# A change to a kernel

A Trainium2 kernel in raw Bass. Each change is traced through the code before it is run; then its result is given, and at the end why.

## The inputs

The reference program's inputs, by name, type and shape:

~~~text
x: float32 [8, 512, 256]
itok_B_0_7: int32 [8]
condB_tauraws: float32 [8]
cond_256: float32 [8, 64]
condB_bn2: float32 [8]
cond_1024: float32 [8, 256]
L0_cond_weight: float32 [8, 256, 256]
L0_cond_bias: float32 [8, 256]
L0_attn_Wq: float32 [256, 256]
L0_attn_Wk: float32 [256, 256]
L0_attn_Wv: float32 [256, 256]
L0_attn_Wo: float32 [256, 256]
L0_attn_G1: float32 [256, 16]
L0_attn_G2: float32 [16, 256]
L0_attn_gamma: float32 [256]
L0_attn_beta: float32 [256]
L0_attn_theta: float32 [16, 1, 16]
L0_cond2_tau_ctx: float32 []
L0_cond2_Wg: float32 [256, 512]
L0_cond2_bg: float32 [256]
L0_cond2_Wn1: float32 [64, 256]
L0_cond2_bn1: float32 [64]
L0_cond2_Wsoma: float32 [256, 256]
L0_cond2_bsoma: float32 [256]
L0_cond2_Wtemp: float32 [256, 256]
L0_cond2_btemp: float32 [256]
L0_cond2_Wout: float32 [256, 256]
L0_cond2_gamma: float32 [256]
L0_cond2_beta: float32 [256]
L0_ffn_w_gate: float32 [1024, 256]
L0_ffn_w_up: float32 [1024, 256]
L0_ffn_w_down: float32 [256, 1024]
~~~

## The kernel

This version passes the check below. Parts that the changes do not touch are left out, as marked.

~~~python
import concourse.bass as bass
from concourse import mybir
from contextlib import ExitStack
import numpy as np
NB, NT, CH = 8, 512, 256
NJ = 4
P = 128
NC, NU = NB * NJ, NB * 2
MAGIC = 12582912.0
WP = {}
_off = 0
for _n, _w in (("g1", 256), ("g2", 256), ("wo", 512), ("wg", 1024), ("wn1", 256), ("wsoma", 512), ("wtemp", 512),
# ... lines 13 to 25 left out
for _n, _w in (("ident", 128), ("mask", 128), ("diff", 32), ("low", 32), ("sub", 4), ("ncol", 4), ("tail", 1), ("pexp", 512)):
    CP[_n] = (_off, _off + _w)
    _off += _w
CPN = _off
PE_PERIOD = (
    ("mod", 1, -1), ("cond", 1, 1), ("ztr", 2, -5), ("gu", 2, -6), ("o", 2, 0), ("e", 2, 1), ("htr", 2, -7), ("ema", 2, -3),
    ("gtr", 2, -2), ("gtr", 2, -1), ("wo", 2, 0), ("gu", 2, -5), ("proj", 2, 2), ("dn", 2, -7), ("o", 2, 1), ("u", 1, -1),
    ("ttr", 1, -2), ("wo", 2, 1), ("temp", 1, -2), ("htr", 2, -6), ("proj", 2, 3), ("xtr", 2, 0), ("wout", 2, -4), ("wout", 2, -3),
    ("dn", 2, -6), ("qtr", 2, 2), ("xtr", 2, 1), ("ktr", 2, 2), ("ema", 2, -2), ("h1", 1, 0), ("soma", 1, 0), ("wsum", 1, 1),
    ("ktr", 2, 3), ("e", 2, 2), ("wg", 1, 0), ("qtr", 2, 3), ("ztr", 2, -4),
)
ACT_PERIOD = (
    ("blg", 1, -2), ("g", 2, -3), ("tk", 2, -5), ("fh", 2, -7), ("th", 2, 0), ("vg", 2, 0), ("ot", 2, -1), ("sin", 1, 0),
    ("tt", 1, -3), ("tp", 1, -3), ("th", 2, 1), ("hq", 2, -8), ("zc", 2, -6), ("tab", 1, 0), ("vg", 2, 1), ("zc", 2, -5),
    ("x1t", 2, -2), ("x1t", 2, -1), ("kT", 2, 0), ("qT", 2, 0), ("h1", 1, -1), ("tk", 2, -4), ("sm", 1, -1), ("kT", 2, 1),
    ("wgt", 1, -1), ("zq", 2, -6), ("qT", 2, 1), ("mt", 1, -1), ("tabs", 1, 0), ("yt", 1, 1), ("fh", 2, -6), ("zq", 2, -5),
    ("ot", 2, 0), ("hq", 2, -7), ("g", 2, -2),
)
DVE_PERIOD = (
    ("tab0", 1, 0), ("gt", 1, -2), ("ae", 1, -2), ("em", 2, -1), ("fr", 2, -8), ("og", 2, -2), ("fs", 2, -7), ("fin", 2, -9),
    ("sqk", 2, 0), ("on", 2, -2), ("fr", 2, -7), ("rq", 2, 0), ("og", 2, -1), ("tab1", 1, 0), ("ub", 1, -2), ("sg", 1, -3),
    ("rot", 1, 2), ("on", 2, -1), ("b4", 2, -4), ("sqk", 2, 1), ("rq", 2, 1), ("bn2", 1, -3), ("wred", 1, 0), ("fin", 2, -8),
    ("ctx", 1, -1), ("zn", 1, -3), ("quant", 1, 0), ("em", 2, 0), ("b4", 2, -3), ("tab2", 1, 0), ("fs", 2, -6), ("modv", 1, -1),
)
POOL_PERIOD = (
    ("xb", 2, -2), ("blend1", 1, -2), ("xb", 2, -1), ("rs", 2, -2), ("ml", 1, -2), ("hm", 2, -8), ("rk", 2, 0), ("x1", 2, -2),
# ... lines 52 to 58 stand in the diff
TAKES = {"gg": ("gg",), "wsum": ("wsum",), "cond": ("cond",), "proj": ("qk", "vg"), "qtr": ("qtr",), "ktr": ("ktr",),
         "e": ("e0", "e1", "e2", "e3"), "o": ("o",), "wo": ("wo",), "xtr": ("xtr",), "h1": ("h1",), "mod": ("mod",),
# ... lines 61 to 67 stand in the diff
        for job, a, b in period:
            n = a * k + b
            limit = LIMITS.get(job, a * NU)
            if 0 <= n < limit:
                yield job, n
class Once:
    def __init__(self, e):
        self.e, self.high = e, {}
    def wait_ge(self, sem, value):
        if value > self.high.get(sem, 0):
            self.high[sem] = value
            self.e.wait_ge(sem, value)
def build(nc, x, xT, condW, ids, wpack, wqkv, bpack, cpack, ffnw, out):
    f32, bf16, i32 = mybir.dt.float32, mybir.dt.bfloat16, mybir.dt.int32
    ALU = mybir.AluOpType
    ACT = mybir.ActivationFunctionType
    AX = mybir.AxisListType.X
    ctx = ExitStack()
    with ctx:
        def sb(name, shape, dt=f32):
            return ctx.enter_context(nc.sbuf_tensor(name, shape, dt))
        def sems(engine, names):
            return {n: ctx.enter_context(nc.semaphore(engine + "_" + n)) for n in names.split()}
        W = sb("W", [P, WPN])
        B = sb("B", [P, BPN])
# ... lines 93 to 96 left out
        CS = sb("CS", [P, NJ, 512])
        L32 = sb("L32", [P, 2, 32])
        UBL = sb("UBL", [P, CH])
        END = sb("END", [P, 8])
        ENDS = sb("ENDS", [P, 4, 8])
        LA = sb("LA", [P, 16])
# ... lines 103 to 107 left out
        WS = sb("WS", [P, 8])
        X = sb("X", [P, NJ, CH])
# ... lines 110 to 126 left out
        X1 = sb("X1", [P, 3, NJ, CH])
        X1T = sb("X1T", [P, 2, 2, NT])
        CT = sb("CT", [P, 2, NT])
        WGT = sb("WGT", [P, 2, NT])
        H1 = sb("H1", [65, NT])
        MT = sb("MT", [P, 32])
        MOD = sb("MOD", [P, 2, 2, 8])
        AE = sb("AE", [P, 2, 2, 32])
        MODT = sb("MODT", [P, 2, 16])
        ML = sb("ML", [P, 2, 8, 2, 32])
        G = sb("G", [P, 2, NJ, CH])
        UB = sb("UB", [P, 2, CH])
        B4 = sb("B4", [P, 2, 2, NJ, CH])
        TK = sb("TK", [P, 2, CH])
        TT = sb("TT", [P, 2, NT])
        SM = sb("SM", [P, 2, NT])
        TP = sb("TP", [P, 2, NT])
        BN2 = sb("BN2", [P, 4, 6])
        MV2 = sb("MV2", [P, 4, 2])
        RS2 = sb("RS2", [P, 4, 2])
        ZN = sb("ZN", [P, 4, CH])
        AM = sb("AM", [P, 8, 5])
        ZQ = sb("ZQ", [P, 4, CH], bf16)
        FT = sb("FT", [P, 2, 4])
        FH = sb("FH", [P, 1024])
        HP = sb("HP", [P, 2, 1024])
        X1S = X1[:, 1:3, :, :].rearrange("p a b c -> p (a b c)")
        STG = HP[:, :, :].rearrange("p a b -> p (a b)")
# ... lines 155 to 167 stand in the diff
        place = {key: i for i, key in enumerate(order)}
        taken_out = {
            "gg": lambda n: (a["wgc"], 1), "wsum": lambda n: (v["ws1"], n + 1), "cond": lambda n: (a["yt"], n + 1), "qk": lambda n: (v["sqk"], n + 1),
            "vg": lambda n: (a["vg"], n + 1), "qtr": lambda n: (a["qT"], n + 1), "ktr": lambda n: (a["kT"], n + 1),
            "e0": lambda n: (v["em"], 4 * n + 1), "e1": lambda n: (v["em"], 4 * n + 2),
            "e2": lambda n: (v["em"], 4 * n + 3), "e3": lambda n: (v["em"], 4 * n + 4),
            "o": lambda n: (a["ot"], n + 1), "wo": lambda n: (v["og"], n + 1), "xtr": lambda n: (a["x1t"], n + 1),
            "h1": lambda n: (a["h1"], n + 1), "mod": lambda n: (a["mt"], n + 1), "wg": lambda n: (a["wgt"], n + 1),
            "soma": lambda n: (a["sm"], n + 1), "gtr": lambda n: (a["g"], n + 1), "u": lambda n: (v["ub"], n + 1),
            "ema": lambda n: (a["tk"], n + 1), "ttr": lambda n: (a["tt"], n + 1),
            "temp": lambda n: (a["tp"], n + 1), "wout": lambda n: (a["zc"], n + 1), "ztr": lambda n: (a["zq"], n + 1),
            "g0": lambda n: (v["fs"], 2 * n + 1), "p0": lambda n: (v["hp"], 2 * n + 1),
            "g1": lambda n: (v["fs"], 2 * n + 2), "p1": lambda n: (v["hp"], 2 * n + 2),
            "t0": lambda n: (a["hq"], 2 * n + 1), "t1": lambda n: (a["hq"], 2 * n + 2), "dn": lambda n: (v["fin"], n + 1),
        }
        def bank(what, n):
            return banks[place[what, n] % RING]
        def emptied(what, n):
            i = place[what, n] - RING
            return taken_out[order[i][0]](order[i][1]) if i >= 0 else (v["fin"], 0)
        def w_(n):
            return W[:, WP[n][0]:WP[n][1]]
        def b_(n):
            return B[:, BP[n][0]:BP[n][1]]
        def c_(n):
# ... lines 193 to 196 left out
        BL = B4[:, 1, :, :, :].rearrange("p i s c -> p (i s c)")
        bl = BL.rearrange("p (d c) -> p d c", d=8)
        blc = BL.rearrange("p (d c) -> p c d", d=8)
        BLG = W[:, 0:512].rearrange("p (i c) -> p i c", i=2)
        MX = FH[:, 256:512]
# ... lines 202 to 204 left out
        c1, c2 = 6.28125, 0.0019350051879882812
        c3 = TWO_PI - c1 - c2
        FSTG = (X1S, STG, STG)
        def vheads(s):
            q = V[:, s, :]
            return bass.AP(q.tensor, q.offset, [list(q.ap[0]), [64, 8], [48, 2], [1, 16]])
        def vgroup(s, i):
            q = V[:, s, 128 * i:128 * i + 1]
            return bass.AP(q.tensor, q.offset, [list(q.ap[0]), [64, 2], [48, 2], [1, 16]])
        def states(c):
            return 3 * (c // 4) + min(c % 4 + 1, 3)
        block = ctx.enter_context(nc.Block())
        @block.sync
        def _(e0):
            e = Once(e0)
            def load(b):
                e.wait_ge(d["ids"], 16)
                e.wait_ge(a["yt"], 2 * b)
                r = e0.value_load(IDS[0:1, b:b + 1], min_val=0, max_val=NB - 1)
                e0.dma_start(CW[:, :], condW[bass.ds(r, 1), :, :].rearrange("a p n -> (a p) n")).then_inc(d["cw"], 16)
                e0.dma_start(XT[:, :, :], xT[b]).then_inc(d["xt"], 16)
            def xin(c):
                b, j = c // 4, c % 4
                e.wait_ge(g["x1"], c - 3)
# ... lines 229 to 256 stand in the diff
                if n == 2:
                    e.wait_ge(v["fw"], 2)
                e0.dma_start(FSTG[n][:, :], ffnw[n]).then_inc(d[f"ff{n}"], 16)
            e0.dma_start(IDS[:, :], ids).then_inc(d["ids"], 16)
            load(0)
            e0.dma_start(W[:, 0:512], wpack[:, 0:512]).then_inc(d["g12"], 16)
            e0.dma_start(WQ[:, :, 0:768], wqkv).then_inc(d["wq"], 16)
            e0.dma_start(W[:, 512:], wpack[:, 512:]).then_inc(d["wpk"], 16)
            e0.dma_start(B[:, BP["ga"][0]:], bpack[BP["ga"][0]:BPN].partition_broadcast(P)).then_inc(d["bgb"], 16)
            e0.dma_start(BL[:, :], bpack[BLEND].partition_broadcast(P)).then_inc(d["blb"], 16)
            for job, n in jobs(SP_PERIOD):
                if job == "load":
                    if n and n % 2 == 0:
                        load(n // 2)
                elif job == "xin":
                    xin(n)
                elif job == "st":
                    st(n)
                elif job == "ffw":
# ... lines 276 to 287 stand in the diff
            def mm(o, l, r, start=True, stop=True):
                return e0.matmul(o, l, r, start=start, stop=stop, skip_group_check=True)
            def tr(o, i):
                return e0.transpose(o, i, ident)
            def gg(n):
                e.wait_ge(d["g12"], 16)
                g1, g2 = w_("g1")[0:16, :], w_("g2")[0:16, :]
                bk = bank("gg", 0)
                for k in range(2):
                    m = mm(bk[:, k * 256:(k + 1) * 256], g1[:, k * P:(k + 1) * P], g2)
                m.then_inc(t["gg"], 1)
            def cond(u):
                b, tok = u // 2, slice(u % 2 * CH, u % 2 * CH + CH)
                e.wait_ge(d["cw"], 16 * (b + 1))
                e.wait_ge(d["xt"], 16 * (b + 1))
                e.wait_ge(*emptied("cond", u))
                bk = bank("cond", u)
                for o in range(2):
                    for h in range(2):
                        m = mm(bk[:, o * CH:(o + 1) * CH], CW[:, h * 256 + o * P:h * 256 + (o + 1) * P], XT[:, h, tok], h == 0, h == 1)
                m.then_inc(t["cond"], 1)
            def proj(c):
                cols = slice(c % 4 * P, (c % 4 + 1) * P)
                e.wait_ge(a["yt"], c // 2 + 1)
                e.wait_ge(d["wq"], 16)
# ... lines 313 to 319 left out
            def qtr(c):
                e.wait_ge(d["cpk"], 16)
                e.wait_ge(v["rq"], c + 1)
# ... lines 323 to 332 left out
            def energies(c):
# ... lines 334 to 343 left out
                if j < NJ - 1:
                    e.wait_ge(a["vg"], c + 1)
                    if c:
                        e.wait_ge(v["ss"], states(c - 1))
# ... lines 348 to 350 left out
            def outs(c):
                j, s = c % 4, c % 2
                e.wait_ge(v["em"], 4 * (c + 1))
                e.wait_ge(a["vg"], c + 1)
                if j:
                    e.wait_ge(v["ss"], states(c - 1))
# ... lines 357 to 377 left out
            def xtr(c):
                e.wait_ge(g["x1"], c + 1)
                e.wait_ge(*emptied("xtr", c))
                for i in range(2):
                    m = tr(bank("xtr", c)[:, i * P:(i + 1) * P], X1[:, c // 4 % 3, c % 4, i * P:(i + 1) * P])
                m.then_inc(t["xtr"], 1)
            def h1(u):
                k, tok = u // 2 % 2, slice(u % 2 * CH, u % 2 * CH + CH)
                e.wait_ge(a["x1t"], 2 * u + 2)
                e.wait_ge(*emptied("h1", u))
                wn1 = w_("wn1").rearrange("p (k n) -> p k n", k=2)
                for h in range(2):
                    m = mm(bank("h1", u)[:, 0:CH], wn1[:, h, :], X1T[:, k, h, tok], h == 0, h == 1)
                m.then_inc(t["h1"], 1)
# ... lines 392 to 400 left out
            def mod(u):
                e.wait_ge(a["h1"], u + 1)
                e.wait_ge(*emptied("mod", u))
                e.wait_ge(v["h1"], 1)
# ... lines 405 to 424 left out
            def ends(u):
# ... lines 426 to 429 left out
                for q in range(2):
                    j = 2 * i + q
                    m = mm(bank("u", u)[32 * j:32 * j + 32, 0:256], AE[:, i, q, :], G[:, b % 2, j, :])
                m.then_inc(t["u"], 1)
            def ema(c):
# ... lines 435 to 437 left out
                e.wait_ge(v["px"], 1)
                e.wait_ge(*emptied("ema", c))
                bk = bank("ema", c)
                for i in range(2):
                    for q in range(4):
                        mm(bk[32 * q:32 * q + 32, 0:256], ML[:, u % 2, 2 * q + s, i, :], B4[:, s, i, q, :], i == 0, False)
                e.wait_ge(v["ub"], u + 1)
                mm(bk[:, 0:256], PX[:, j * P:(j + 1) * P], UB[:, c // 4 % 2, :], False, True).then_inc(t["ema"], 1)
# ... lines 446 to 475 left out
            def gu(c):
                e.wait_ge(a["zq"], c + 1)
                e.wait_ge(v["fw"], 2)
# ... lines 479 to 493 left out
            def dn(c):
                e.wait_ge(a["hq"], 2 * c + 2)
                e.wait_ge(v["fw"], 3)
# ... lines 497 to 501 left out
            def wsum(n):
                e.wait_ge(v["wsm"], n + 1)
                e.wait_ge(g["one"], 1)
                e.wait_ge(*emptied("wsum", n))
                mm(bank("wsum", n)[:, 0:1], ONES[:, :].to_broadcast([P, P]), WS[:, n:n + 1]).then_inc(t["wsum"], 1)
            does = {"gg": gg, "cond": cond, "proj": proj, "qtr": qtr, "ktr": ktr, "e": energies, "o": outs, "wo": wo, "xtr": xtr,
                    "h1": h1, "soma": soma, "mod": mod, "wg": wg, "gtr": gtr, "u": ends, "ema": ema, "ttr": ttr, "temp": temp,
                    "wout": wout, "ztr": ztr, "gu": gu, "htr": htr, "dn": dn, "wsum": wsum}
            for job, n in jobs(PE_PERIOD, [("gg", 0)]):
                does[job](n)
        @block.scalar
        def _(e0):
# ... lines 514 to 516 left out
            def sin(n):
                for cs, red in ((0, RED), (1, RED2)):
                    e.wait_ge(v["red"], cs + 1)
                    dst = CS[:, :, :].rearrange("p j (h c d) -> p j h c d", h=16, c=2)[:, :, :, cs, :]
                    m = af(dst, red.rearrange("p (j h d) -> p j h d", j=NJ, h=16), ACT.Sin)
                m.then_inc(a["sin"], 1)
            def tab(n):
                e.wait_ge(v["p1"], 1)
                p1, p2 = FH[:, 0:16], FH[:, 16:32]
                af(p2, p1, ACT.Exp, scale=-1.0).then_inc(a["p2"], 1)
                e.wait_ge(a["p2"], 1)
                af(p1, p2, ACT.Ln, bias=1.0).then_inc(a["sp"], 1)
                e.wait_ge(g["ex"], 1)
                af(bl, bl, ACT.Exp).then_inc(a["ex"], 1)
            def tabs(n):
                e.wait_ge(v["la"], 1)
                e.wait_ge(d["cpk"], 16)
                af(ALC[:, :], LA[:, 8:9], ACT.Exp)
                for i in range(2):
                    af(L32[:, i, :], c_("diff"), ACT.Exp, scale=LA[:, 10 + i:11 + i])
                af(END[:, :], LA[:, 0:8], ACT.Exp, scale=c_("tail"))
                af(FH[:, 512:1024], PX, ACT.Exp, scale=LA[:, 9:10]).then_inc(a["tab"], 1)
            def blg(n):
                e.wait_ge(g["bl"], 1)
                for r in range(4):
                    af(BLG[32 * r:32 * r + 32, :, :], bl[32 * r:32 * r + 32, 2 * r:2 * r + 2, :], ACT.Copy).then_inc(a["blg"], 1)
# ... lines 543 to 549 left out
            def th(c):
                e.wait_ge(t["proj"], 2 * c + 1)
                e.wait_ge(v["rq"], c - 1)
                e.wait_ge(g["rk"], c - 1)
                af(TH[:, c % 2, :], bank("qk", c)[:, :], ACT.Tanh, scale=0.5).then_inc(a["th"], 1)
            def vg(c):
                e.wait_ge(t["proj"], 2 * c + 2)
                e.wait_ge(v["og"], c - 2)
# ... lines 558 to 579 left out
            def h1(u):
                e.wait_ge(t["h1"], u + 1)
                e.wait_ge(t["mod"], u - 1)
                af(H1[0:64, u % 2 * CH:u % 2 * CH + CH], bank("h1", u)[0:64, 0:CH], ACT.Gelu, bias=w_("bn1")[0:64, :]).then_inc(a["h1"], 1)
            def mt(u):
                m = slice(16 * (u % 2), 16 * (u % 2) + 16)
                e.wait_ge(t["mod"], u + 1)
                e.wait_ge(v["modv"], u - 1)
                af(MT[:, m], bank("mod", u)[:, m], ACT.Tanh, scale=0.5).then_inc(a["mt"], 1)
            def wgt(u):
                tok = slice(u % 2 * CH, u % 2 * CH + CH)
                e.wait_ge(t["wg"], u + 1)
                e.wait_ge(v["hb"], 1)
                e.wait_ge(t["gtr"], 2 * u - 2)
                for o in range(2):
                    m = af(WGT[:, o, tok], bank("wg", u)[:, o * CH:(o + 1) * CH], ACT.Tanh, bias=HB[:, o:o + 1], scale=0.5)
                m.then_inc(a["wgt"], 1)
            def sm(u):
                tok = slice(u % 2 * CH, u % 2 * CH + CH)
                e.wait_ge(t["soma"], u + 1)
                e.wait_ge(v["sg"], u - 1)
                for o in range(2):
                    m = af(SM[:, o, tok], bank("soma", u)[:, o * CH:(o + 1) * CH], ACT.Gelu, bias=w_("bsoma")[:, o:o + 1])
                m.then_inc(a["sm"], 1)
            def gg(c):
# ... lines 605 to 611 stand in the diff
                e.wait_ge(t["ttr"], c // 2)
                af(TK[:, c % 2, :], bank("ema", c)[:, 0:256], ACT.Copy).then_inc(a["tk"], 1)
            def tt(u):
                e.wait_ge(t["ttr"], u + 1)
                e.wait_ge(t["temp"], u - 1)
                af(TT[:, :, u % 2 * CH:u % 2 * CH + CH], bank("ttr", u)[:, :].rearrange("p (k n) -> p k n", k=2), ACT.Copy).then_inc(a["tt"], 1)
            def tp(u):
                tok = slice(u % 2 * CH, u % 2 * CH + CH)
                e.wait_ge(t["temp"], u + 1)
                e.wait_ge(v["hb"], 1)
                e.wait_ge(t["wout"], 2 * u - 2)
                for o in range(2):
                    m = af(TP[:, o, tok], bank("temp", u)[:, o * CH:(o + 1) * CH], ACT.Tanh, bias=HB[:, 4 + o:5 + o], scale=0.5)
                m.then_inc(a["tp"], 1)
            def zc(c):
                e.wait_ge(t["wout"], c + 1)
                e.wait_ge(t["ztr"], c - 3)
                af(ZN[:, c % 4, :], bank("wout", c)[:, 0:256], ACT.Copy).then_inc(a["zc"], 1)
            def zq(c):
                e.wait_ge(t["ztr"], c + 1)
                e.wait_ge(t["gu"], 2 * (c - 3))
                af(ZQ[:, c % 4, :], bank("ztr", c)[:, 0:256], ACT.Copy, bias=-MAGIC).then_inc(a["zq"], 1)
            def fh(c):
                for n in range(2):
                    e.wait_ge(t["gu"], 2 * c + n + 1)
# ... lines 637 to 648 left out
            does = {"sin": sin, "tab": tab, "tabs": tabs, "yt": yt, "th": th, "vg": vg, "qT": qT, "kT": kT, "ot": ot, "x1t": x1t, "h1": h1, "mt": mt,
                    "wgt": wgt, "sm": sm, "g": gg, "tk": tk, "tt": tt, "blg": blg, "tp": tp, "zc": zc, "zq": zq, "fh": fh, "hq": hq}
            for job, n in jobs(ACT_PERIOD):
                does[job](n)
        @block.vector
        def _(e0):
# ... lines 655 to 657 left out
            def ts(o, x, s1, op0, s2=None, op1=None):
                return e0.tensor_scalar(o, x, s1, None, op0) if op1 is None else e0.tensor_scalar(o, x, s1, s2, op0, op1)
            def stt(o, x, s, y, op0, op1):
                return e0.scalar_tensor_tensor(o, x, s, y, op0, op1)
            def red(o, x, op, absolute=False):
                return e0.tensor_reduce(o, x, AX, op, apply_absolute_value=absolute)
            def rot(n):
                e.wait_ge(d["thb"], 16)
                e.wait_ge(d["cpk"], 16)
                for j in range(NJ):
                    m = ts(ANG[:, j * 256:(j + 1) * 256], b_("theta"), c_("ncol")[:, j:j + 1], ALU.mult)
                m.then_inc(v["rot"], 1)
                e.wait_ge(v["rot"], 1)
                for cs, r, off in ((0, RED, 0.25), (1, RED2, 0.0)):
                    k = 1 + 6 * cs
                    ts(RND, ANG, 1.0 / TWO_PI, ALU.mult, off, ALU.add).then_inc(v["rot"], 1)
                    e.wait_ge(v["rot"], k + 1)
                    ts(RND, RND, MAGIC, ALU.add, MAGIC, ALU.subtract).then_inc(v["rot"], 1)
                    e.wait_ge(v["rot"], k + 2)
                    stt(r, RND, -c1, ANG, ALU.mult, ALU.add).then_inc(v["rot"], 1)
                    e.wait_ge(v["rot"], k + 3)
                    stt(r, RND, -c2, r, ALU.mult, ALU.add).then_inc(v["rot"], 1)
                    e.wait_ge(v["rot"], k + 4)
                    stt(r, RND, -c3, r, ALU.mult, ALU.add).then_inc(v["rot"], 1)
                    e.wait_ge(v["rot"], k + 5)
                    ts(r, r, off * TWO_PI, ALU.add, 3.1415925, ALU.min).then_inc(v["rot"], 1)
                    e.wait_ge(v["rot"], k + 6)
                    ts(r, r, -3.1415925, ALU.max).then_inc(v["red"], 1)
# ... lines 686 to 696 stand in the diff
            def tab1(n):
                e.wait_ge(a["sp"], 1)
                stt(LA[:, :], LA[:, :], 0.0, FH[:, 0:16], ALU.max, ALU.add).then_inc(v["la3"], 1)
                e.wait_ge(v["la3"], 1)
# ... lines 701 to 709 stand in the diff
                stt(PX, PX, 1.0, FH[:, 512:1024], ALU.min, ALU.mult).then_inc(v["px"], 1)
            def wred(n):
                e.wait_ge(d[f"ff{n}"], 16)
                red(WS[:, n:n + 1], FSTG[n][:, :], ALU.add, True).then_inc(v["wsm"], 1)
            def quant(n):
                s = FSTG[n]
                e.wait_ge(t["wsum"], n + 1)
                ts(WS[:, n:n + 1], bank("wsum", n)[:, 0:1], 1.0 / 262144, ALU.mult, 1e-5, ALU.max).then_inc(v["ws1"], 1)
# ... lines 718 to 727 stand in the diff
                    ts(WS[:, 7:8], WS[:, 0:1], 0.5, ALU.mult).then_inc(v["wsx"], 1)
            def sqk(c):
                e.wait_ge(a["th"], c + 1)
                s = TH[:, c % 2, :]
                stt(s, s, 1.0, bank("qk", c)[:, :], ALU.add, ALU.mult).then_inc(v["sqk"], 1)
            def rq(c):
                e.wait_ge(v["sqk"], c + 1)
                e.wait_ge(a["sin"], 1)
                e.wait_ge(t["qtr"], c - 1)
                q = TH[:, c % 2, 0:256].rearrange("p (h d) -> p h d", h=16)
                tt(QP[:, c % 2, :].rearrange("p (h c d) -> p h c d", h=16, c=2), q.unsqueeze(2).to_broadcast([P, 16, 2, 16]),
                   CS[:, c % 4, :].rearrange("p (h c d) -> p h c d", h=16, c=2), ALU.mult).then_inc(v["rq"], 1)
            def em(c):
                e.wait_ge(t["e"], c + 1)
                e.wait_ge(t["o"], c)
                for i in range(4):
                    tt(EB[:, i, :, :], bank(f"e{i}", c)[:, :].rearrange("p (g n) -> p g n", g=4),
                       mask.unsqueeze(1).to_broadcast([P, 4, P]), ALU.mult).then_inc(v["em"], 1)
                if c % 4 < NJ - 1:
                    e.wait_ge(t["smm"], states(c))
                    tt(SS[:, c % 2, :].rearrange("p (i a n) -> p i a n", i=4, a=4), SB[:, 0:256].rearrange("p (i a n) -> p i a n", i=4, a=4),
                       c_("sub").unsqueeze(1).unsqueeze(3).to_broadcast([P, 4, 4, 16]), ALU.mult).then_inc(v["ss"], 1)
            def og(c):
                s = c % 2
                e.wait_ge(t["wo"], c + 1)
                e.wait_ge(g["x1"], c - 1)
                stt(OG[:, s, :], TG[:, c % 3, :], 1.0, bank("wo", c)[:, 0:256], ALU.add, ALU.mult).then_inc(v["og"], 1)
                e.wait_ge(v["og"], c + 1)
                e0.bn_stats(BN[:, s, :], OG[:, s, :]).then_inc(v["bn"], 1)
                e.wait_ge(v["bn"], c + 1)
                e0.bn_aggr(MV[:, s, :], BN[:, s, :]).then_inc(v["mv"], 1)
            def on(c):
                s = c % 2
                e.wait_ge(g["rs"], c + 1)
                ts(OG[:, s, :], OG[:, s, :], MV[:, s, 0:1], ALU.subtract, RS[:, s, 1:2], ALU.mult).then_inc(v["on"], 1)
            def scan(u):
                k, i, tok = u // 2 % 2, u % 2, slice(u % 2 * CH, u % 2 * CH + CH)
                e.wait_ge(a["x1t"], 2 * u + 2)
                e.wait_ge(t["wg"], u - 1)
                e.wait_ge(a["tab"], 1)
                for h in range(2):
                    if i:
                        e.wait_ge(v["ctx"], 2 * u)
                    e0.tensor_tensor_scan(CT[:, h, tok], ALC[:, 0:1].to_broadcast([P, CH]), X1T[:, k, h, tok],
                                          CT[:, h, CH - 1:CH] if i else 0.0, ALU.mult, ALU.add).then_inc(v["ctx"], 1)
# ... lines 773 to 779 stand in the diff
                e.wait_ge(v["modv"], u + 1)
                e.wait_ge(v["px"], 1)
                e.wait_ge(t["u"], u - 1)
                tt(AE[:, i, :, :].rearrange("p j (s d) -> p j s d", s=4), MOD[:, i, :, :].unsqueeze(2).to_broadcast([P, 2, 4, 8]),
                   ENDS[:, :, :].unsqueeze(1).to_broadcast([P, 2, 4, 8]), ALU.mult).then_inc(v["ae"], 1)
            def gt(u):
                k, tok = u // 2 % 2, slice(u % 2 * CH, u % 2 * CH + CH)
                e.wait_ge(a["wgt"], u + 1)
                stt(WGT[:, :, tok], WGT[:, :, tok], 1.0, X1T[:, k, :, tok], ALU.add, ALU.mult).then_inc(v["gt"], 1)
# ... lines 789 to 801 stand in the diff
            def sg(u):
                tok = slice(u % 2 * CH, u % 2 * CH + CH)
                e.wait_ge(a["tp"], u + 1)
                e.wait_ge(a["sm"], u + 1)
                stt(TP[:, :, tok], TP[:, :, tok], 1.0, SM[:, :, tok], ALU.add, ALU.mult).then_inc(v["sg"], 1)
            def bn2(u):
                for c in (2 * u, 2 * u + 1):
                    e.wait_ge(a["zc"], c + 1)
                    e0.bn_stats(BN2[:, c % 4, :], ZN[:, c % 4, :]).then_inc(v["bn2"], 1)
                for c in (2 * u, 2 * u + 1):
                    e.wait_ge(v["bn2"], c + 1)
                    e0.bn_aggr(MV2[:, c % 4, :], BN2[:, c % 4, :]).then_inc(v["mv2"], 1)
            def zn(u):
                pair = [(c, ZN[:, c % 4, :], AM[:, c % 8, :]) for c in (2 * u, 2 * u + 1)]
                for c, z, m in pair:
                    e.wait_ge(g["rs2"], c + 1)
                    ts(z, z, MV2[:, c % 4, 0:1], ALU.subtract, RS2[:, c % 4, 1:2], ALU.mult).then_inc(v["z1"], 1)
                for c, z, m in pair:
                    e.wait_ge(v["z1"], c + 1)
                    tt(z, z, b_("gc"), ALU.mult).then_inc(v["z2"], 1)
                for c, z, m in pair:
                    e.wait_ge(v["z2"], c + 1)
                    tt(z, z, b_("bc"), ALU.add).then_inc(v["z3"], 1)
                for c, z, m in pair:
                    e.wait_ge(v["z3"], c + 1)
                    red(m[:, 0:1], z, ALU.max, True).then_inc(v["z4"], 1)
                for c, z, m in pair:
                    e.wait_ge(v["z4"], c + 1)
                    ts(m[:, 1:2], m[:, 0:1], 1e-5, ALU.max, 1.0 / 127, ALU.mult).then_inc(v["z5"], 1)
                for c, z, m in pair:
                    e.wait_ge(v["z5"], c + 1)
                    e0.reciprocal(m[:, 2:3], m[:, 1:2]).then_inc(v["z6"], 1)
                e.wait_ge(v["wsx"], 1)
                for c, z, m in pair:
                    tt(m[:, 4:5], m[:, 1:2], WS[:, 7:8], ALU.mult).then_inc(v["f0"], 1)
                for c, z, m in pair:
                    e.wait_ge(v["z6"], c + 1)
                    ts(z, z, m[:, 2:3], ALU.mult, MAGIC, ALU.add).then_inc(v["zm"], 1)
                for c, z, m in pair:
                    stt(m[:, 3:4], m[:, 1:2], m[:, 1:2], WS[:, 6:7], ALU.mult, ALU.mult).then_inc(v["r1"], 1)
            def fs(c):
                s = c % 2
                e.wait_ge(v["fw"], 3)
                for n in range(2):
                    cols = slice(n * 512, (n + 1) * 512)
                    e.wait_ge(a["fh"], 2 * c + n + 1)
                    stt(FH[:, cols], FH[:, cols], 1.0, bank(f"g{n}", c)[:, :], ALU.add, ALU.mult).then_inc(v["fs"], 1)
# ... lines 849 to 851 left out
            def fr(c):
# ... lines 853 to 856 left out
                red(f[:, 0:1], HP[:, s, :], ALU.max, True).then_inc(v["r2"], 1)
                e.wait_ge(v["r2"], c + 1)
                e.wait_ge(v["r1"], c + 1)
                ts(f[:, 1:2], f[:, 0:1], m[:, 3:4], ALU.mult, 1e-5, ALU.max).then_inc(v["r3"], 1)
                e.wait_ge(v["r3"], c + 1)
                e0.reciprocal(f[:, 2:3], f[:, 1:2]).then_inc(v["r4"], 1)
                ts(f[:, 3:4], f[:, 1:2], WS[:, 2:3], ALU.mult, 1.0 / 127, ALU.mult)
                e.wait_ge(v["r4"], c + 1)
                ts(f[:, 2:3], f[:, 2:3], m[:, 3:4], ALU.mult, 127.0, ALU.mult).then_inc(v["fq"], 1)
            def fin(c):
                e.wait_ge(t["dn"], c + 1)
                e.wait_ge(v["fq"], c + 1)
                r = X1[:, c // 4 % 3, c % 4, :]
                stt(r, bank("dn", c)[:, 0:256], FT[:, c % 2, 3:4], r, ALU.mult, ALU.add).then_inc(v["fin"], 1)
            e0.memset(H1[64:65, :], 1.0).then_inc(v["h1"], 1)
            e0.memset(EPS[:, 0:1], 64e-5)
            e0.memset(EPS[:, 1:2], 4e-5)
            e0.memset(EPS[:, 2:3], -0.5).then_inc(v["eps"], 1)
            e.wait_ge(d["cpk"], 16)
            e0.tensor_copy(IDB[:, :], ident).then_inc(v["idb"], 1)
            does = {"rot": rot, "tab0": tab0, "tab1": tab1, "tab2": tab2, "wred": wred, "quant": quant, "sqk": sqk, "rq": rq, "em": em, "og": og,
                    "on": on, "ctx": scan, "modv": modv, "ae": ae, "gt": gt, "ub": ub, "b4": b4, "sg": sg, "bn2": bn2, "zn": zn, "fs": fs, "fr": fr, "fin": fin}
            for job, n in jobs(DVE_PERIOD):
                does[job](n)
        @block.gpsimd
        def _(e0):
            e = Once(e0)
            def tt(o, x, y, op):
                return e0.tensor_tensor(o, x, y, op)
            def rk(c):
                e.wait_ge(v["sqk"], c + 1)
                e.wait_ge(a["sin"], 1)
                e.wait_ge(t["o"], c - 1)
                k = TH[:, c % 2, 256:512].rearrange("p (h d) -> p h d", h=16)
                tt(KP[:, c % 2, :].rearrange("p (h c d) -> p h c d", h=16, c=2), k.unsqueeze(2).to_broadcast([P, 16, 2, 16]),
                   CS[:, c % 4, :].rearrange("p (h c d) -> p h c d", h=16, c=2), ALU.mult).then_inc(g["rk"], 1)
            def xb(c):
                j = c % 4
                e.wait_ge(d[f"x{j}"], 16 * (c // 4 + 1))
                e.wait_ge(d["bgb"], 16)
                tt(X[:, j, :], X[:, j, :], b_("ba"), ALU.add).then_inc(g["xb"], 1)
            def rs(c):
                s = c % 2
                e.wait_ge(v["mv"], c + 1)
                e.wait_ge(v["eps"], 1)
                e.wait_ge(v["on"], c - 1)
                e0.tensor_scalar(RS[:, s, 0:1], MV[:, s, 1:2], EPS[:, 0:1], None, ALU.add).then_inc(g["rs0"], 1)
                e.wait_ge(g["rs0"], c + 1)
                tt(RS[:, s, 1:2], RS[:, s, 0:1], EPS[:, 2:3], ALU.pow).then_inc(g["rs"], 1)
            def x1(c):
                b, j, s = c // 4, c % 4, c % 2
                e.wait_ge(v["on"], c + 1)
# ... lines 909 to 915 stand in the diff
            def rs2(c):
                s = c % 4
                e.wait_ge(v["mv2"], c + 1)
                e.wait_ge(v["z1"], c - 3)
                e0.tensor_scalar(RS2[:, s, 0:1], MV2[:, s, 1:2], EPS[:, 1:2], None, ALU.add).then_inc(g["rt0"], 1)
                e.wait_ge(g["rt0"], c + 1)
                tt(RS2[:, s, 1:2], RS2[:, s, 0:1], EPS[:, 2:3], ALU.pow).then_inc(g["rs2"], 1)
            def hm(c):
                s = c % 2
                e.wait_ge(v["fq"], c + 1)
                e0.tensor_scalar(HP[:, s, :], HP[:, s, :], FT[:, s, 2:3], MAGIC, ALU.mult, ALU.add).then_inc(g["hx"], 1)
                e.wait_ge(g["hx"], c + 1)
                e.wait_ge(t["htr"], 2 * c)
# ... lines 929 to 935 stand in the diff
                   MODT[:, s, :].rearrange("p (q i) -> p q i", q=8).unsqueeze(3).to_broadcast([P, 8, 2, 32]), ALU.mult).then_inc(g["ml"], 1)
            def blend0(n):
# ... lines 938 to 944 stand in the diff
            e0.memset(V[:, :, :], 0.0).then_inc(g["v0"], 1)
            does = {"rk": rk, "xb": xb, "rs": rs, "x1": x1, "rs2": rs2, "hm": hm, "blend0": blend0, "blend1": blend1, "ml": ml}
            for job, n in jobs(POOL_PERIOD):
                does[job](n)
def _cols(a, k):
    a = np.asarray(a)
    return np.ascontiguousarray(a.reshape(k, P, -1).transpose(1, 0, 2).reshape(P, -1))
def _pad(a):
    a = np.asarray(a)
    o = np.zeros((P, a.shape[1]), a.dtype)
    o[:a.shape[0]] = a
    return o
def _wide(a):
    o = np.zeros((a.shape[0], P), a.dtype)
    o[:, :a.shape[1]] = a
    return o
def _constants():
    p, f = np.arange(P)[:, None], np.arange(P)[None, :]
    tok = np.arange(512)[None, :]
    parts = {
        "ident": np.eye(P), "mask": (f >= p) * 1.0, "diff": np.maximum(f[:, :32] - p % 32, 0), "low": (f[:, :32] >= p % 32) * 1.0,
        "sub": (p // 32 == f[:, :4]) * 1.0,
        "ncol": p + 128 * np.arange(4)[None, :], "tail": 31 - p % 32, "pexp": np.maximum(tok - 32 * (p // 8) - 31, 0),
    }
    return np.concatenate([np.asarray(parts[n], np.float32) for n in CP], axis=1)
def kernel(**inputs):
# ... lines 971 to 1003 left out
    args = [nc.dram_tensor(n, v.shape, _mybir.dt.from_np(v.dtype), kind="ExternalInput").ap() for n, v in arrays.items()]
    o = nc.dram_tensor("out", (8, 4, P, 256), _mybir.dt.float32, kind="ExternalOutput").ap()
# ... lines 1006 to 1008 left out
~~~

## The check

Each version is built for the chip and then run in the instruction-level simulator with its race detector on. The run must end, and the outputs must be finite and agree with the reference within bounds. A version can fail by a data race, a semaphore race, a deadlock, NaN or inf, wrong values, a read of memory that it has not written, or a refusal by the build. The simulator fills memory that was never written with NaN and refuses most reads of bytes that still belong to an earlier tile.

## Change 1, to the kernel above

~~~diff
--- before.py
+++ after.py
@@ -52,7 +52,7 @@
     ("rs", 2, -1), ("x1", 2, -1), ("hm", 2, -7), ("rk", 2, 1), ("rs2", 2, -6), ("blend0", 1, 2), ("rs2", 2, -5),
 )
 SP_PERIOD = (
-    ("ubl", 1, 0), ("st", 2, -11), ("xin", 2, 5), ("modt", 1, 0), ("load", 1, 3), ("st", 2, -10), ("ffw", 1, 3), ("g4", 1, 0),
+    ("uw", 1, 0), ("ubl", 1, 0), ("st", 2, -11), ("xin", 2, 5), ("mw", 1, 0), ("mr", 1, 0), ("load", 1, 3), ("st", 2, -10), ("ffw", 1, 3), ("gw", 2, 0), ("gw", 2, 1), ("gr", 2, 0), ("gr", 2, 1),
     ("xin", 2, 6),
 )
 PERIODS = range(-3, NU + 6)
@@ -61,7 +61,7 @@
          "wg": ("wg",), "soma": ("soma",), "gtr": ("gtr",), "u": ("u",), "ema": ("ema",), "ttr": ("ttr",), "temp": ("temp",), "wout": ("wout",),
          "ztr": ("ztr",), "gu": ("g0", "p0", "g1", "p1"), "htr": ("t0", "t1"), "dn": ("dn",)}
 RING = 7
-LIMITS = {"sin": 1, "blg": 1, "rot": 1, "tab": 1, "tabs": 1, "tab0": 1, "tab1": 1, "tab2": 1, "blend0": 1, "blend1": 1, "ubl": 1, "wred": 3, "wsum": 3, "quant": 3, "ffw": 3}
+LIMITS = {"sin": 1, "blg": 1, "rot": 1, "tab": 1, "tabs": 1, "tab0": 1, "tab1": 1, "tab2": 1, "blend0": 1, "blend1": 1, "uw": 1, "ubl": 1, "wred": 3, "wsum": 3, "quant": 3, "ffw": 3}
 def jobs(period, first=()):
     yield from first
     for k in PERIODS:
@@ -155,13 +155,16 @@
         HM = sb("HM", [P, 1024], bf16)
         IDB = sb("IDB", [P, P], bf16)
         HQ = sb("HQ", [P, 2, 1024], bf16)
+        GS = nc.dram_tensor("g_rows", (2, 32, NJ, CH), f32, kind="Internal").ap()
+        MS = nc.dram_tensor("mod_rows", (2, 2, NJ, 32, 4, 2), f32, kind="Internal").ap()
+        US = nc.dram_tensor("blend_rows", (8, CH), f32, kind="Internal").ap()
         banks = [ctx.enter_context(nc.psum_tensor(f"ps{i}", [P, 512], f32)) for i in range(8)]
         SB = banks[7]
         d = sems("dma", "ids cpk thb g12 wq wpk bgb blb ubl xt cw" + "".join(f" ff{i}" for i in range(3))
-                 + "".join(f" x{j}" for j in range(NJ)) + "".join(f" st{i}" for i in range(12)) + " mt0 mt1 g4")
+                 + "".join(f" x{j}" for j in range(NJ)) + "".join(f" st{i}" for i in range(6)) + " uw mw0 mw1 mr0 mr1 gw0 gw1 gr0 gr1")
         t = sems("pe", "gg wsum cond proj qtr ktr e smm o wo xtr h1 mod wg soma gtr u ema ttr temp wout ztr gu htr dn")
         a = sems("act", "wgc sin p2 sp tab ex yt th vg qT kT ot x1t h1 mt wgt sm g tk tt tp zc blg zq fh hq")
-        v = sems("dve", "h1 idb eps rot red hb la0 la1 p1 la3 la px mx mx1 mx2 wsm ws1 ws2 wq1 wq2 fw wsx sqk rq em ss og bn mv "
+        v = sems("dve", "h1 idb eps rot red hb la1 p1 la3 la px mx wsm ws1 ws2 wq fw wsx sqk rq em ss og bn mv "
                  "on ctx modv ae gt ub b4 sg bn2 mv2 z1 z2 z3 z4 z5 z6 zm f0 fs hp r1 r2 r3 r4 fq fin")
         g = sems("pool", "one ub0 v0 ex bl ml xb rk rs0 rs xg x1 rt0 rs2 hx hm")
         order = [(what, n) for job, n in jobs(PE_PERIOD, [("gg", 0)]) for what in TAKES.get(job, ())]
@@ -229,28 +232,37 @@
                 e0.dma_start(X[:, j, :], x[b, :, j, :]).then_inc(d[f"x{j}"], 16)
             def st(c):
                 e.wait_ge(v["fin"], c + 1)
-                e0.dma_start(out[c // 4, c % 4], X1[:, c // 4 % 3, c % 4, :]).then_inc(d[f"st{c % 12}"], 16)
+                e0.dma_start(out[c // 4, c % 4], X1[:, c // 4 % 3, c % 4, :]).then_inc(d[f"st{c // 2 % 6}"], 16)
+            def uw(n):
+                e.wait_ge(g["bl"], 1)
+                e0.dma_start(US, BL[0:1, :].rearrange("p (d c) -> p d c", d=8)).then_inc(d["uw"], 16)
             def ubl(n):
-                e.wait_ge(g["bl"], 1)
-                for j in range(16):
-                    e0.dma_start(UBL[8 * j:8 * j + 8, :], BL[0:1, :].rearrange("p (d c) -> p d c", d=8)).then_inc(d["ubl"], 16)
-            def g4(u):
-                j = 2 * (u % 2)
-                e.wait_ge(a["g"], 2 * u + 2)
-                e.wait_ge(t["ema"], 2 * u)
+                e.wait_ge(d["uw"], 16)
+                e0.dma_start(UBL[:, :], US.unsqueeze(0).to_broadcast([16, 8, CH])).then_inc(d["ubl"], 16)
+            def gw(c):
+                s = c % 2
+                e.wait_ge(a["g"], c + 1)
+                e.wait_ge(d[f"gr{s}"], 16 * (c // 2))
+                e0.dma_start(GS[s].rearrange("i q c -> q i c"), G[:, c // 4 % 2, c % 4, :]).then_inc(d[f"gw{s}"], 16)
+            def gr(c):
+                s = c % 2
+                e.wait_ge(t["ema"], c - 1)
                 e.wait_ge(a["blg"], 4)
-                e.wait_ge(d["ubl"], 256)
-                for sub in range(4):
-                    for r in range(4):
-                        e0.dma_start(B4[32 * r:32 * r + 32, :, 0, sub, :], G[32 * sub:32 * sub + 32, u // 2 % 2, j:j + 2, :]).then_inc(d["g4"], 16)
-            def modt(u):
+                e.wait_ge(d["ubl"], 16)
+                e.wait_ge(d[f"gw{s}"], 16 * (c // 2 + 1))
+                e0.dma_start(B4[:, s, 0, :, :].rearrange("p q c -> p (q c)"), GS[s].rearrange("i q c -> i (q c)").unsqueeze(0).to_broadcast([4, 32, NJ * CH])).then_inc(d[f"gr{s}"], 16)
+            def mw(u):
                 s = u % 2
                 e.wait_ge(v["modv"], u + 1)
+                e.wait_ge(d[f"mr{s}"], 64 * (u // 2))
+                e0.dma_start(MS[s].rearrange("j q i r n -> (q i) j (r n)"), MOD[:, s, :, :]).then_inc(d[f"mw{s}"], 16)
+            def mr(u):
+                s = u % 2
                 e.wait_ge(g["ml"], u - 1)
-                for sub in range(4):
-                    for r in range(4):
-                        e0.dma_start(MODT[32 * r:32 * r + 32, s, 4 * sub:4 * sub + 4].rearrange("p (j i) -> p j i", j=2),
-                                     MOD[32 * sub:32 * sub + 32, s, :, 2 * r:2 * r + 2]).then_inc(d[f"mt{s}"], 16)
+                e.wait_ge(d[f"mw{s}"], 16 * (u // 2 + 1))
+                for r in range(4):
+                    e0.dma_start(MODT[32 * r:32 * r + 32, s, :].rearrange("p (m n) -> p m n", n=2),
+                                 MS[s, :, :, :, r, :].rearrange("j q i n -> i (j q) n")).then_inc(d[f"mr{s}"], 16)
             def ffw(n):
                 if n == 1:
                     e.wait_ge(v["red"], 2)
@@ -276,12 +288,18 @@
                     ffw(n)
                 elif job == "ubl":
                     ubl(n)
-                elif job == "modt":
-                    modt(n)
-                elif job == "g4":
-                    g4(n)
-            for i in range(12):
-                e.wait_ge(d[f"st{i}"], 16 * len(range(i, NC, 12)))
+                elif job == "uw":
+                    uw(n)
+                elif job == "gw":
+                    gw(n)
+                elif job == "gr":
+                    gr(n)
+                elif job == "mw":
+                    mw(n)
+                elif job == "mr":
+                    mr(n)
+            for i in range(6):
+                e.wait_ge(d[f"st{i}"], 32 * len(range(i, NU, 6)))
         @block.tensor
         def _(e0):
             e = Once(e0)
@@ -605,7 +623,7 @@
                 u = c // 2
                 e.wait_ge(t["gtr"], c + 1)
                 e.wait_ge(t["u"], u - 3)
-                e.wait_ge(d["g4"], 256 * (u - 3))
+                e.wait_ge(d[f"gw{c % 2}"], 16 * (c // 2 - 3))
                 af(G[:, c // 4 % 2, c % 4, :], bank("gtr", c)[:, 0:256], ACT.Copy).then_inc(a["g"], 1)
             def tk(c):
                 e.wait_ge(t["ema"], c + 1)
@@ -686,11 +704,11 @@
             def tab0(n):
                 e.wait_ge(d["wpk"], 16)
                 ts(HB[:, :], W[:, WP["bg"][0]:WP["bg"][0] + 6], 0.5, ALU.mult).then_inc(v["hb"], 1)
-                e0.memset(LA[:, :], 0.0).then_inc(v["la0"], 1)
-                e.wait_ge(v["la0"], 1)
+                e0.memset(LA[:, :], 0.0).then_inc(v["la1"], 1)
+                e.wait_ge(v["la1"], 1)
                 e0.tensor_copy(LA[:, 0:9], b_("tau")).then_inc(v["la1"], 1)
                 e0.tensor_copy(LA[:, 9:12], W[:, WP["taurow"][0]:WP["taurep"][1]]).then_inc(v["la1"], 1)
-                e.wait_ge(v["la1"], 2)
+                e.wait_ge(v["la1"], 3)
                 stt(FH[:, 0:16], LA[:, :], -1.0, LA[:, :], ALU.mult, ALU.max).then_inc(v["p1"], 1)
                 e.wait_ge(d["blb"], 16)
                 red(MX[:, :], blc, ALU.max).then_inc(v["mx"], 1)
@@ -701,9 +719,9 @@
                 ts(LA[:, :], LA[:, :], -1.0, ALU.mult).then_inc(v["la"], 1)
             def tab2(n):
                 e.wait_ge(a["ex"], 1)
-                red(MX[:, :], blc, ALU.add).then_inc(v["mx1"], 1)
-                e.wait_ge(v["mx1"], 1)
-                e0.reciprocal(MX[:, :], MX[:, :]).then_inc(v["mx2"], 1)
+                red(MX[:, :], blc, ALU.add).then_inc(v["mx"], 1)
+                e.wait_ge(v["mx"], 2)
+                e0.reciprocal(MX[:, :], MX[:, :]).then_inc(v["mx"], 1)
                 e.wait_ge(a["tab"], 1)
                 tt(L32[:, :, :], L32[:, :, :], c_("low").unsqueeze(1).to_broadcast([P, 2, 32]), ALU.mult)
                 tt(ENDS[:, :, :], END[:, :].unsqueeze(1).to_broadcast([P, 4, 8]), c_("sub").unsqueeze(2).to_broadcast([P, 4, 8]), ALU.mult)
@@ -718,10 +736,10 @@
                 e.wait_ge(v["ws1"], n + 1)
                 e0.reciprocal(WS[:, 3 + n:4 + n], WS[:, n:n + 1]).then_inc(v["ws2"], 1)
                 e.wait_ge(v["ws2"], n + 1)
-                ts(s[:, :], s[:, :], WS[:, 3 + n:4 + n], ALU.mult, MAGIC, ALU.add).then_inc(v["wq1"], 1)
-                e.wait_ge(v["wq1"], n + 1)
-                ts(s[:, :], s[:, :], MAGIC + 1, ALU.min, MAGIC - 1, ALU.max).then_inc(v["wq2"], 1)
-                e.wait_ge(v["wq2"], n + 1)
+                ts(s[:, :], s[:, :], WS[:, 3 + n:4 + n], ALU.mult, MAGIC, ALU.add).then_inc(v["wq"], 1)
+                e.wait_ge(v["wq"], 2 * n + 1)
+                ts(s[:, :], s[:, :], MAGIC + 1, ALU.min, MAGIC - 1, ALU.max).then_inc(v["wq"], 1)
+                e.wait_ge(v["wq"], 2 * n + 2)
                 ts(FW[:, n, :], s[:, :], MAGIC, ALU.subtract).then_inc(v["fw"], 1)
                 if n == 1:
                     stt(WS[:, 6:7], WS[:, 0:1], 0.5, WS[:, 1:2], ALU.mult, ALU.mult)
@@ -773,7 +791,7 @@
             def modv(u):
                 i = u % 2
                 e.wait_ge(a["mt"], u + 1)
-                e.wait_ge(d[f"mt{i}"], 256 * (u // 2))
+                e.wait_ge(d[f"mw{i}"], 16 * (u // 2))
                 ts(MOD[:, i, :, :], MT[:, 16 * i:16 * i + 16].rearrange("p (j d) -> p j d", j=2), 0.25, ALU.mult, 0.5, ALU.add).then_inc(v["modv"], 1)
             def ae(u):
                 i = u % 2
@@ -789,13 +807,13 @@
             def ub(u):
                 rows = slice(64 * (u % 2), 64 * (u % 2) + 64)
                 e.wait_ge(t["u"], u + 1)
-                e.wait_ge(d["ubl"], 256)
+                e.wait_ge(d["ubl"], 16)
                 e.wait_ge(g["ub0"], 1)
                 e.wait_ge(t["ema"], 2 * u)
                 tt(UB[rows, u // 2 % 2, :], bank("u", u)[rows, 0:256], UBL[rows, :], ALU.mult).then_inc(v["ub"], 1)
             def b4(c):
                 s = c % 2
-                e.wait_ge(d["g4"], 256 * (c // 2 + 1))
+                e.wait_ge(d[f"gr{s}"], 16 * (c // 2 + 1))
                 for i in (1, 0):
                     m = tt(B4[:, s, i, :, :], B4[:, s, 0, :, :], BLG[:, i, :].unsqueeze(1).to_broadcast([P, NJ, CH]), ALU.mult)
                 m.then_inc(v["b4"], 1)
@@ -909,7 +927,7 @@
                 tt(OG[:, s, :], OG[:, s, :], b_("ga"), ALU.mult).then_inc(g["xg"], 1)
                 e.wait_ge(g["xg"], c + 1)
                 e.wait_ge(g["xb"], c + 1)
-                e.wait_ge(d[f"st{c % 12}"], 16 * (c // 12))
+                e.wait_ge(d[f"st{c // 2 % 6}"], 32 * (c // 12))
                 if 4 <= c < 12:
                     e.wait_ge(v["fw"], 1)
                 tt(X1[:, b % 3, j, :], OG[:, s, :], X[:, j, :], ALU.add).then_inc(g["x1"], 1)
@@ -929,7 +947,7 @@
                 e0.tensor_scalar(HM[:, :], HP[:, s, :], -MAGIC, 1.0, ALU.add, ALU.mult).then_inc(g["hm"], 1)
             def ml(u):
                 s = u % 2
-                e.wait_ge(d[f"mt{s}"], 256 * (u // 2 + 1))
+                e.wait_ge(d[f"mr{s}"], 64 * (u // 2 + 1))
                 e.wait_ge(v["px"], 1)
                 e.wait_ge(t["ema"], 2 * u - 2)
                 tt(ML[:, s, :, :, :], L32[:, :, :].unsqueeze(1).to_broadcast([P, 8, 2, 32]),
@@ -938,7 +956,7 @@
                 e.wait_ge(v["mx"], 1)
                 tt(bl, bl, MX[:, :].unsqueeze(1).to_broadcast([P, 8, CH]), ALU.subtract).then_inc(g["ex"], 1)
             def blend1(n):
-                e.wait_ge(v["mx2"], 1)
+                e.wait_ge(v["mx"], 3)
                 tt(bl, bl, MX[:, :].unsqueeze(1).to_broadcast([P, 8, CH]), ALU.mult).then_inc(g["bl"], 1)
             e0.memset(ONES[:, :], 1.0).then_inc(g["one"], 1)
             e0.memset(UB[:, :, :], 0.0).then_inc(g["ub0"], 1)
~~~

### Trace

1. Inventory, in diff order.
- SP_PERIOD: `ubl`, `modt`, `g4` become `uw`, `ubl`, `mw`, `mr`, `gw` x2, `gr` x2. LIMITS gains `uw`.
- New DRAM tensors: GS (2,32,4,256), MS (2,2,4,32,4,2), US (8,256).
- Semaphores: st0..5 replace st0..11; uw, mw0/1, mr0/1, gw0/1, gr0/1 and wq are new; mt0/1, g4, la0, mx1, mx2, wq1, wq2 go.
- SP bodies rewritten: `st`, `uw`, `ubl`, `gw`, `gr`, `mw`, `mr`; the dispatch and final waits follow.
- ACT `gg` waits on gw. DVE: `tab0` (la1), `tab2` (mx), `quant` (wq), `modv` (mw), `ub` (ubl 16), `b4` (gr).
- Pool: `x1` (st), `ml` (mr), `blend1` (mx 3).

2. Stores. `st(c)` increments `st{c // 2 % 6}`. Stores 0, 1, 12, 13, 24, 25 use st0. `x1(12)` waits 32*(12//12) = 32, which takes both of stores 0 and 1 in full, because store 12 cannot be issued before x1(12) and fin(12). `x1(13)` asks for 32 again and Once drops it, but its slot belonged to store 1, already covered. `x1(24)` waits 64, the sum of four stores. Could a partial mix of two DMAs meet a wait? Every wait equals the total of everything issued by then, so no. Final: i=0 gives len(range(0,16,6)) = 3, 96 = six stores of 16; i=4 gives 2, 64 = stores 8, 9, 20, 21. The totals agree.

3. Blend rows. `uw` waits `g["bl"]` 1, writes US from BL[0:1]; `ubl` waits uw 16, then fills UBL from a [16,8,256] view. UBL[8j+d] = US[d], the same as the sixteen former copies. The DMA page of the Trainium skill asks for the completion semaphore between a DMA and one that reads its result; `e.wait_ge(d["uw"], 16)` is that. BL aliases B4 slot 1: gr(1) overwrites it only after `d["ubl"]` 16, which follows uw's read, and after `a["blg"]` 4. SP stalls at k=0 on `g["bl"]`, as the former `ubl` did at the head of the same period, so the position makes no new cycle.

4. G through DRAM. `gw(c)` writes GS[s] viewed as "q i c" from 128 partitions, p = 32q+i, so GS[s][i][q] = G[32q+i]. `gr(c)` writes B4[32r+i, s, 0, q] = GS[s][i][q]. The old form put G[32*sub+i] in B4[32r+i, j, 0, sub]. Identical.
Counts: gw(2) waits gr0 16*1, issued as gr(0) one period earlier. gw(0) waits 0. gr(0) waits gw0 16; gr(31) waits gw1 16*16, and gw(31) is the sixteenth on gw1. Each semaphore has one DMA in flight.
WAR on B4: gr(c) waits ema c-1, that is ema(c-2) done, the previous reader of slot c%2. WAR on G: ACT g(c) waits gw{c%2} 16*(c//2-3); for c=8 that is 16, gw(0) done. For c=31 it is 192, twelve odd writes up to c=23. Closed.
Is the shape pair [4,32,256] against [128,256] accepted? Both hold 32768 elements, and the passing code already paired [8,256] with [1,8,256]. The SBUF side keeps its single partition dim 0, so the partition rule of the SBUF page is kept. The builder's own shape check is not printed, so a small doubt stays.

5. Deadlock on order: at period k SP issues gw(2k), gw(2k+1), gr(2k), gr(2k+1). The strongest PE wait is ema 2k, the value that g4(k) had; the strongest ACT wait is g 2k+2, again the same. mw(k) waits modv k+1 and mr(k-2); mr(k) waits ml k-1. These match modt. No cycle.

6. MOD and MODT semaphores. mw(u) waits mr{s} 64*(u//2): u=2 needs the four reads of u=0. mr(u) waits mw{s} 16*(u//2+1). `modv(2)` waits mw0 16, so MOD is free of the read by mw(0). `ml(u)` waits 64*(u//2+1), four reads each. Ordering is sound.

7. MOD layout. MS[s] is [j,q,i,r,n]; strides 1024, 256, 8, 2, 1. The view "(q i) j (r n)" merges, since 32*8 = 256, giving [128,2,8] like MOD[:, s]. So MS[s,j,q,i,r,n] = MOD[32q+i, s, j, 2r+n].
The read is `"j q i n -> i (j q) n"` into `"p (m n) -> p m n"`. Hence MODT[32r+i, s, 2m+n] with m = 4j+q.
The old read wrote `4 * sub:4 * sub + 4` with "(j i)", j=2: index 4*sub+2j+n, so m = 2*sub+j. Is the permutation taken up by a reader?

8. `ml` views MODT as "p (q i)" with q=8 and writes ML[:, s, m, :, :] in the same order, unchanged. `ema` reads `ML[:, u % 2, 2 * q + s, i, :]` beside `B4[:, s, i, q, :]`; no hunk touches it. The lines that define s are omitted, but s indexes B4's chunk slot in the same call, so it is the chunk parity j.
By hand, chunk parity 0:
- q=0: m=0, new content j=0, q=0. Right.
- q=1: m=2, content j=0, q=2. Needs q=1.
- q=2: m=4, content j=1, q=0. Needs j=0, q=2.
- q=3: m=6, content j=1, q=2. Needs j=0, q=3.
Parity 1: m=1,3,5,7 give (0,1), (0,3), (1,1), (1,3), against (1,0), (1,1), (1,2), (1,3). Only the last is right.
Six of eight blocks are weighted with the modulation of other tokens. Every value is finite and written.

9. Does it reach the output? MOD is 0.25*tanh+0.5 of a per-token network, so rows differ. ema goes through TK, ttr, the wout product, the normalisation and the FFN, which `fin` adds to X1 and `st` stores. Meanwhile `ae` uses the true MOD, so the end states and the within-chunk part disagree. How large the token-to-token spread is, and the bound, are not visible.

10. Remaining DVE merges. la1: memset 1, copies 2 and 3, wait 3. mx: 1, then 2, reciprocal 3; `blend1` waits 3; tab2's overwrite of MX follows `a["ex"]`, which follows blend0's `g["ex"]`. wq: n=0 gives 1, 2; n=2 gives 5, 6; waits 2n+1 and 2n+2 match. All close.

11. Weighing: synchronisation counts balance throughout, and a build refusal over DMA shapes is only a slight chance. The certain fault on every schedule is the (j q) order in `mr` against the 2q+s index in `ema`. The forecast is a run that ends with finite but wrong outputs, unless the modulation varies too little to pass the bound.

Verdict before the run: it gives wrong values (chance of passing: 9 in 100).

### Result

The version deadlocked.

~~~text
DeadlockException: Deadlock detected!
simulate(): machine quiescent with 18 timeline(s) still parked — deadlock:
  core 0 I-2312: parked on SemWait { wait: SyncWait { sync_type: semaphore, id: 246, ant_name: Some("pool_x1"), wait_mode: sem_ge_imm, wait_value: Some(13), wait_reg: None }, receive_overhead_ns: 29 }
  core 0 I-298: parked on SemWait { wait: SyncWait { sync_type: semaphore, id: 246, ant_name: Some("pool_x1"), wait_mode: sem_ge_imm, wait_value: Some(13), wait_reg: None }, receive_overhead_ns: 0 }
  core 0 I-5794: parked on SemWait { wait: SyncWait { sync_type: semaphore, id: 153, ant_name: Some("pe_wout"), wait_mode: sem_ge_imm, wait_value: Some(9), wait_reg: None }, receive_overhead_ns: 8 }
  core 0 I-7671: parked on SemWait { wait: SyncWait { sync_type: semaphore, id: 244, ant_name: Some("pool_rs"), wait_mode: sem_ge_imm, wait_value: Some(14), wait_reg: None }, receive_overhead_ns: 7 }
[cut]
~~~

## Trying a fix

The SP queue and Pool block each other over stores 0 and 1; step 2 checked only totals. Two entries wait for `pool_x1` 13, which x1(12) must supply. They fit `xin(16)` on SP and `xtr(12)` on PE; the message names no engine. After the change x1(12) waits `st0` 32, stores 0 and 1. SP issues `st(0)` and then `xin(16)` at k=5, but `st(1)` at k=6, behind that `xin(16)`. `pool_rs` 14, `on(13)`, and `pe_wout` 9, `zc(8)`, trail. A repair must let x1(12) wait for store 0 alone without a sharer in flight. Residues modulo 6 do this with the six semaphores kept; moving `st` jobs would disturb the order. Elsewhere, `ema` still indexes ML as 2q+s while `mr` delivers (j q), the fault of steps 7 and 8; its index is mended too.

~~~diff
--- before.py
+++ after.py
@@ -233,5 +233,5 @@
             def st(c):
                 e.wait_ge(v["fin"], c + 1)
-                e0.dma_start(out[c // 4, c % 4], X1[:, c // 4 % 3, c % 4, :]).then_inc(d[f"st{c // 2 % 6}"], 16)
+                e0.dma_start(out[c // 4, c % 4], X1[:, c // 4 % 3, c % 4, :]).then_inc(d[f"st{c % 6}"], 16)
             def uw(n):
                 e.wait_ge(g["bl"], 1)
@@ -300,5 +300,5 @@
                     mr(n)
             for i in range(6):
-                e.wait_ge(d[f"st{i}"], 32 * len(range(i, NU, 6)))
+                e.wait_ge(d[f"st{i}"], 16 * len(range(i, NC, 6)))
         @block.tensor
         def _(e0):
@@ -459,5 +459,5 @@
                 for i in range(2):
                     for q in range(4):
-                        mm(bk[32 * q:32 * q + 32, 0:256], ML[:, u % 2, 2 * q + s, i, :], B4[:, s, i, q, :], i == 0, False)
+                        mm(bk[32 * q:32 * q + 32, 0:256], ML[:, u % 2, 4 * s + q, i, :], B4[:, s, i, q, :], i == 0, False)
                 e.wait_ge(v["ub"], u + 1)
                 mm(bk[:, 0:256], PX[:, j * P:(j + 1) * P], UB[:, c // 4 % 2, :], False, True).then_inc(t["ema"], 1)
@@ -928,5 +928,5 @@
                 e.wait_ge(g["xg"], c + 1)
                 e.wait_ge(g["xb"], c + 1)
-                e.wait_ge(d[f"st{c // 2 % 6}"], 32 * (c // 12))
+                e.wait_ge(d[f"st{c % 6}"], 16 * (c // 6 - 1))
                 if 4 <= c < 12:
                     e.wait_ge(v["fw"], 1)
~~~

x1(12) now needs only store 0, issued before `xin(16)`; x1(18) needs stores 0 and 6. Store c-6 is issued only after x1(c): SP has passed an `xin` wait that covers it or, from store 21 on, `gw(31)`. So no uncounted increment races. Final totals are 96 for residues 0 and 1, 80 for the rest. The `ema` index now matches 4j+q. What remains is a reader of ML, or a meaning of s, in left-out lines, which is a small risk. Chance of passing: 89 in 100.

The patched version passed the check.

The run confirms that the deadlock is gone and that no race appears; the patched version was not run on a chip. The patch cures the cycle, keeps the six store semaphores and gives up only the pairing of neighbouring stores on one of them. The run does not show that the old index would have failed. Issuing `xin(16)` after `st(1)`, with a lower offset for that `xin` entry of `SP_PERIOD` and a place behind `st`, is another possible repair. The paragraph before the patch was therefore too strict in saying that a repair must let `x1(12)` wait for store 0 alone.

## Why change 1 failed

The rule comes from the code: a queue cannot pass its own blocked wait, so every increment that a wait counts needs an issue point that does not depend on that wait. Before the change, `st{c % 12}` made `x1(12)` count store 0 alone, issued ahead of `xin(16)`. A chip would hang too, since the Trainium skill's page on debugging hangs lists unsatisfiable semaphore waits as a cause (not run).

The trace in hindsight. Step 2 had the deciding number: "`x1(12)` waits 32 ... which takes both of stores 0 and 1 in full". It tested only whether partial counts could meet the wait, not when SP issues store 1. Its sentence "Every wait equals the total of everything issued by then" is false: when SP reaches `xin(16)` only store 0 has been issued on `st0`, 16 of the 32 that `x1(12)` asks for. Step 5 then closed with "No cycle" after comparing the jobs that replace `g4` and `modt`. It never visited `xin`, whose `g["x1"]` wait sits between the two stores. Placing `st(0)`, `xin(16)` and `st(1)` in periods would have shown the cycle.

Steps 7 and 8 named a second mismatch, the `"j q i n -> i (j q) n"` order against `2 * q + s`. The index arithmetic recounts as written, with six of eight blocks displaced, and the patched version mends it. The deadlock came before any output could be compared. The runs shown here leave open whether it would break the bounds, as step 9 did; step 11 called it "the certain fault on every schedule".

To carry over. When two DMAs come to share one semaphore and a consumer's wait rises to cover both, find where the issuing queue places the second DMA, and check that no wait ahead of it there depends on that consumer.
